# A change to a kernel

A Trainium2 kernel in raw Bass. Each change is traced through the code before it is run; then its result is given, and at the end why.

## The inputs

From the reference program:

~~~python
kernel_name = 'mk_flamingo_gated_d1_seqx_r8_a998d9'
~~~

The reference program's inputs, by name, type and shape:

~~~text
x: float32 [4, 256, 256]
ctx_1024: float32 [4, 256, 128]
g_xattn: float32 [1]
g_ffn: float32 [1]
L0_xattn_in_proj_w: float32 [256, 128]
L0_xattn_conv_w: float32 [256, 4]
L0_xattn_conv_b: float32 [256]
L0_xattn_x_proj_w: float32 [40, 256]
L0_xattn_dt_proj_w: float32 [256, 8]
L0_xattn_dt_proj_b: float32 [256]
L0_xattn_A_log: float32 [256, 16]
L0_xattn_D: float32 [256]
L0_ffn_gate_w: float32 [256, 8]
L0_ffn_w0: float32 [8, 256, 512]
L0_ffn_w1: float32 [8, 256, 512]
L0_ffn_wo: float32 [8, 512, 256]
L0_ffn_decoder_segment_ids: int32 [4, 256]
L0_ffn_decoder_positions: int32 [4, 256]
~~~

## The kernel

This version passes the check below. Parts that the changes do not touch are left out, as marked.

~~~python
from contextlib import ExitStack
import numpy as np
import concourse.bass as bass
from concourse import mybir
F32 = mybir.dt.float32
F32R = mybir.dt.float32r
I32 = mybir.dt.int32
U32 = mybir.dt.uint32
ALU = mybir.AluOpType
ACT = mybir.ActivationFunctionType
AX_X = mybir.AxisListType.X
P = 128
B, L, DX = 4, 256, 256
DM, DI, DS, DC, DR = 128, 256, 16, 4, 8
E, MH, TOPK = 8, 512, 2
TOK = B * L
NBLK = TOK // P
NQ = 2
# ... lines 19 to 21 left out
NT = NQ * DS * 2
SLOTS = (TOK * TOPK - E) // P + E
# ... lines 24 to 28 left out
ADD_NEXT_AT = 59
ROUTER_AT, LOGITS_AT, STATS_AT = 57, 60, (56, 57, 59)
RAW_AT, LOW_AT, ROOT_AT = 4, 3, 62
UNROLL = 6
WARM = 1
# ... lines 34 to 42 stand in the diff
RING = 4
C_RING = 4
def build(nc, x, ctx_1024, g_xattn, g_ffn, in_proj_w, conv_w, conv_b, x_proj_w, dt_proj_w, dt_proj_b,
          A_log, D, gate_w, w0, w1, wo, out):
    stack = ExitStack()
    with stack:
        def sb(name, shape, dt=F32):
            return stack.enter_context(nc.sbuf_tensor(name, shape, dt))
        def sem(name):
# ... lines 52 to 62 left out
        ctx_sb = early_part(NBLK * DM).rearrange("p (t d) -> p t d", t=NBLK)
# ... lines 64 to 80 left out
        zs = in_WO(2).rearrange("p e k n -> p (e k n)").rearrange("p (t d) -> p t d", t=NBLK)
        C_rep = in_WO(3).rearrange("p e k n -> p (e k n)").rearrange("p (r t) -> p r t", r=C_RING)
# ... lines 83 to 91 left out
        xn = u[:, :, :, :].rearrange("p q h t -> p (q h t)").rearrange("p (t d) -> p t d", t=NBLK)
        at_xs = nc.sbuf_base
        xs = sb("xs", [P, NBLK, DX])
        x_cols = xs[:, :, :].rearrange("p t (d k) -> p t k d", k=2)
        z_cols = zs.rearrange("p t (l r) -> p t r l", r=2)
        ident = sb("ident", [P, P])
        ones = sb("ones", [P, P])
        scaled_id = sb("scaled_id", [P, P])
        mean_mat = sb("mean_mat", [P, P])
        before = sb("before", [P, P])
# ... lines 102 to 110 left out
        stats = sb("stats", [P, 2, NBLK, 6])
        mv = sb("mv", [P, 2, NBLK, 2])
        vare = sb("vare", [P, 2, NBLK])
        std = sb("std", [P, 2, NBLK])
        rstd = sb("rstd", [P, 2, NBLK])
# ... lines 116 to 120 left out
        ended = lg[:, 0:SLOTS * E].rearrange("p (s e) -> p s e", e=E)
        gc, gc_gz = sb("gc", [P, 2, E]), sb("gc_gz", [P, 2, E])
        base = sb("base", [P, NBLK, E])
        logits = sb("logits", [P, NBLK, E])
        top = sb("top", [P, NBLK, 8])
        topi = sb("topi", [P, NBLK, 8], U32)
# ... lines 127 to 129 left out
        spare_id = sb("spare_id", [P, 1])
        hot = sb("hot", [P, NQ, TOPK, QBLK, E])
        mask = sb("mask", [P, E, NBLK])
        rank = sb("rank", [P, NBLK, E])
        carry = sb("carry", [P, E, NBLK])
        upto = sb("upto", [P, E, NBLK])
        iota_k = sb("iota_k", [P, E, NBLK])
        over = sb("over", [P, E, NBLK])
        tiles = sb("tiles", [P, E])
        tile_end = sb("tile_end", [P, E])
        first_slot = sb("first_slot", [P, E])
        iota_s = sb("iota_s", [P, SLOTS, E])
        iota_c = sb("iota_c", [P, 1, COLS])
        slot_f = sb("slot_f", [P, SLOTS])
        slot_tab = sb("slot_tab", [P, SLOTS], I32)
# ... lines 145 to 151 left out
        spare = sb("spare", [P, COLS])
        y_at = sb("y_at", [P, COLS], U32)
        x_at = sb("x_at", [P, COLS], U32)
        gap = sb("gap", [P, NBLK])
        egap = sb("egap", [P, NBLK])
        eden = sb("eden", [P, NBLK])
        wts = sb("wts", [P, NQ, TOPK, QBLK])
        w_at = sb("w_at", [P, COLS])
# ... lines 160 to 166 left out
        slot_w = overlay("slot_w", [P, 2, NQ * TOPK * QBLK, COLS], at_dA)
        w_hi, w_lo = (overlay(name, [P, NQ * TOPK * QBLK], at_dA + (6 + i) * 512) for i, name in enumerate(("w_hi", "w_lo")))
        slot_id = overlay("slot_id", [P, NQ * TOPK * QBLK, COLS], at_hC + 2 * DX * 4)
# ... lines 170 to 175 left out
        W0_hi, W1_hi = overlay("W0_hi", [P, E, 2, MH], at_W0_hi), overlay("W1_hi", [P, E, 2, MH], at_W1_hi)
# ... lines 177 to 179 left out
        PD = [stack.enter_context(nc.psum_tensor(f"PD{i}", [P, 512], F32)) for i in range(2)]
        PU = [stack.enter_context(nc.psum_tensor(f"PU{i}", [P, 512], F32)) for i in range(2)]
        PY = stack.enter_context(nc.psum_tensor("PY", [P, 2, QT], F32))
        PZ = [stack.enter_context(nc.psum_tensor(f"PZ{i}", [P, 512], F32)) for i in range(2)]
        bank = [PD[0][:, :], PD[1][:, :], PU[0][:, :], PU[1][:, :], PY[:, 0, :], PY[:, 1, :], PZ[0][:, :], PZ[1][:, :]]
        xprojT_ps = [bank[3][:, h * 64:h * 64 + DR + 2 * DS] for h in range(2)]
        dtwT_ps = [bank[3][0:DR, (h + 1) * P:(h + 2) * P] for h in range(2)]
        gc_ps = bank[3][:, 3 * P:3 * P + 2 * E]
        dt_w_ps = bank[6]
        inwT_ps = bank[0][:, 0:2 * P]
        XI = {(0, 0): bank[0], (1, 0): bank[2], (1, 1): bank[5]}
        CONV = bank[1]
        DRAW = [bank[i] for i in (6, 7, 6, 7)]
# ... lines 193 to 200 stand in the diff
        tapw_ok, ctxT_ps, ctxT_ok, ctxT_act, tapT_ps, tapT_ok = map(sem, ("tapw_ok", "ctxT_ps", "ctxT_ok", "ctxT_act", "tapT_ps", "tapT_ok"))
        smallT_ps, small_ok, Aexp_ok, Aneg_ok, sel_ok = map(sem, ("smallT_ps", "small_ok", "Aexp_ok", "Aneg_ok", "sel_ok"))
        tanh_ok, stats_ok, ln_var, rstd_ok, nmr_ok, zs_ok = map(sem, ("tanh_ok", "stats_ok", "ln_var", "rstd_ok", "nmr_ok", "zs_ok"))
        inwT_ps_ok, inwT_ok, xi_ps = map(sem, ("inwT_ps_ok", "inwT_ok", "xi_ps"))
        taps_ok = {(q, h): sem(f"taps_ok{q}{h}") for q, h in ((0, 0), (1, 0), (1, 1))}
        conv_ps, u_ok, xd_ps, dt_ok, bc_hi, bc_lo, draw_ps, abs_ok, relu_ok, sp_exp_ok, sp_ln_ok, one_plus, rest_ok = map(
            sem, ("conv_ps", "u_ok", "xd_ps", "dt_ok", "bc_hi", "bc_lo", "draw_ps", "abs_ok", "relu_ok", "sp_exp_ok", "sp_ln_ok",
                  "one_plus", "rest_ok"))
        delta_ok, du_ok = sem("delta_ok"), sem("du_ok")
        delta_ps, delta_copied, du_pool = map(sem, ("delta_ps", "delta_copied", "du_pool"))
        dec_clear, b_ps, c_ps, c_ok = sem("dec_clear"), sem("b_ps"), sem("c_ps"), sem("c_ok")
        diag_ok, gz_ok, x2_ps, logits_ok = sem("diag_ok"), sem("gz_ok"), sem("x2_ps"), sem("logits_ok")
        exp_done, dbu_done, scan_done, hc_done, y_done = map(sem, ("exp_done", "dbu_done", "scan_done", "hc_done", "y_done"))
        row_f_ok = sem("row_f_ok")
        x_stored, row_hot_ok, slot_id_ok, table_ps, y_at_ok, x_at_ok = map(
            sem, ("x_stored", "row_hot_ok", "slot_id_ok", "table_ps", "y_at_ok", "x_at_ok"))
        x2_ok, stats2_ok, ln_var2, rstd2_ok, nmr2_ok, xn_ok, logit_ps = map(
            sem, ("x2_ok", "stats2_ok", "ln_var2", "rstd2_ok", "nmr2_ok", "xn_ok", "logit_ps"))
        gc_ok, xT_turned, xT_kept, base_ps, base_kept = map(
            sem, ("gc_ok", "xT_turned", "xT_kept", "base_ps", "base_kept"))
# ... lines 221 to 227 stand in the diff
        dtwT_ok, dt_w_made, dt_w_ok, first_tap, base_ok = map(sem, ("dtwT_ok", "dt_w_made", "dt_w_ok", "first_tap", "base_ok"))
        relu_act, tap_act, gate_ps, gc_gz_ok, gz_id_ok = map(sem, ("relu_act", "tap_act", "gate_ps", "gc_gz_ok", "gz_id_ok"))
        x_in = [sem("x_in0"), sem("x_in1")]
        xT_ps, xT_ok, g_ps, u_ps, silu_ok, hid_ok, hidT_ps, hidT_ok, hidT_split, WO_ok, WO_split, y_ps, y_sb = map(
            sem, ("xT_ps", "xT_ok", "g_ps", "u_ps", "silu_ok", "hid_ok", "hidT_ps", "hidT_ok", "hidT_split", "WO_ok", "WO_split",
                  "y_ps", "y_sb"))
        y_out = [sem("y_out0"), sem("y_out1")]
        slot_hot_ok, wts_ok, slot_w_ok, w_at_ps, w_at_ok = map(sem, ("slot_hot_ok", "wts_ok", "slot_w_ok", "w_at_ps", "w_at_ok"))
        stored = sem("stored")
        block = stack.enter_context(nc.Block())
        u_made = (1, 3, 2, 4)
        def whole_part(i):
            w, e, k = SPLITS[i]
            return (W0, W1)[w][:, e, k, :]
        def hi_part(i):
            w, e, k = SPLITS[i]
            return (W0_hi, W1_hi)[w][:, e, k, :]
        def lo_part(i):
            w, e, k = SPLITS[i]
            return (W0_lo, W1_lo)[w][:, e, k, :]
        @block.sync
        def _(sp):
# ... lines 250 to 256 left out
            for i, gv in enumerate((g_xattn, g_ffn)):
                sp.dma_start(gates[:, i:i + 1], gv.rearrange("(a n) -> a n", a=1).to_broadcast((P, 1))).then_inc(ld["gates"], 16)
# ... lines 259 to 278 left out
            sp.wait_ge(hc_done, NT - 1)
            sp.wait_ge(exp_done, NT)
            sp.wait_ge(dbu_done, NT)
            load_WO(0)
            load_WO(1)
            sp.wait_ge(last_hc, 1)
# ... lines 285 to 290 left out
            for i in range(2):
                sp.wait_ge(y_out[i], 16 * ((SLOTS + 1 - i) // 2))
        @block.gpsimd
        def _(pool):
            pool.memset(ident[:, :], 0.0).then_inc(consts, 1)
            pool.wait_ge(consts, 1)
            pool.affine_select(out=ident[:, :], in_=ident[:, :], compare_op=ALU.not_equal, fill=1.0, base=0,
# ... lines 298 to 300 left out
            pool.tensor_tensor(sel[:, :], ident[:, BC_HI:BC_HI + 2 * DS], ident[:, BC_LO:BC_LO + 2 * DS], ALU.add).then_inc(sel_ok, 1)
            pool.memset(ones[:, :], 1.0).then_inc(consts, 1)
# ... lines 303 to 326 left out
            for h in range(2):
                pool.tensor_scalar(diag_D[:, h, :], ident[:, :], cols[:, 2, h:h + 1], None, ALU.mult).then_inc(diag_ok, 1)
            pool.wait_ge(tanh_ok, 1)
            pool.tensor_scalar(scaled_id[:, :], ident[:, :], tg[:, 0:1], None, ALU.mult).then_inc(gz_id_ok, 1)
            pool.wait_ge(gc_ok, 1)
            pool.tensor_scalar(gc_gz[:, :, :], gc[:, :, :], tg[:, 0:1], None, ALU.mult).then_inc(gc_gz_ok, 1)
            pool.wait_ge(Aexp_ok, 1)
            pool.tensor_scalar(Aneg[:, :, :], Aneg[:, :, :], -1.0, None, ALU.mult).then_inc(Aneg_ok, 1)
            def drive_input(c):
                pool.wait_ge(delta_copied, c)
                pool.wait_ge(u_ok, 2 * NQ)
                pool.tensor_tensor(du[c], delta[c], u[:, c // 2, c % 2, :], ALU.mult).then_inc(du_pool, 1)
# ... lines 339 to 341 left out
            def times_C(at, end):
                for n in range(at, end):
                    pair = n // 2
                    pool.wait_ge(c_ok, pair + 1)
# ... lines 346 to 348 left out
                    pool.tensor_tensor(hC[:, n % 2, :], states[:, n % RING, :], C_rep[:, pair % C_RING, :], ALU.mult).then_inc(hc_done, 1)
# ... lines 350 to 362 left out
            pool.wait_ge(x_at_ok, 1)
            def x_gather(s):
                if s >= 2:
                    pool.wait_ge(xT_ps, s - 1)
                pool.indirect_dma_start(out=x_tile[s % 2], out_offset=None, in_=x_rows,
                                        in_offset=bass.IndirectOffsetOnAxis(ap=x_at[:, s:s + 1], axis=0)).then_inc(x_in[s % 2], 16)
# ... lines 369 to 371 left out
            for s in range(SLOTS):
# ... lines 373 to 377 left out
                pool.indirect_dma_start(out=out, out_offset=bass.IndirectOffsetOnAxis(ap=y_at[:, s:s + 1], axis=0),
                                        in_=y_tile[s % 2], in_offset=None, compute_op=ALU.add).then_inc(y_out[s % 2], 16)
        @block.scalar
        def _(act):
# ... lines 382 to 388 left out
            act.activation(inwT, inwT_ps, ACT.Copy).then_inc(inwT_ok, 1)
            act.wait_ge(ctxT_ps, 2 * QB * NQ)
            act.wait_ge(ctxT_ok, 1)
            act.activation(ctxT[:, QB:, DC - 1:].rearrange("p b (l r) -> p b r l", r=2),
                           bank[5].rearrange("p (b r l) -> p b r l", b=QB, r=2), ACT.Copy).then_inc(ctxT_act, 1)
            act.wait_ge(tapT_ps, 1)
            act.activation(tapwT[:, 1, :, :].rearrange("p k e -> p (k e)"), bank[7], ACT.Copy).then_inc(tapT_ok, 1)
            act.wait_ge(ld["convw"], 16)
            def start_taps(h):
                act.wait_ge(xi_ps, h + 2)
                act.activation(u[:, 1, h, :], XI[1, h], ACT.Copy, scale=convw[:, h, DC - 1:DC]).then_inc(tap_act, 1)
            def root_first(q):
# ... lines 401 to 404 left out
                act.activation(rstd[:, 0, cut], std[:, 0, cut], ACT.Exp, scale=-0.5).then_inc(rstd_ok, 1)
            root_first(0)
            act.wait_ge(xi_ps, 1)
            act.activation(u[:, 0, 0, :], XI[0, 0], ACT.Copy, scale=convw[:, 0, DC - 1:DC]).then_inc(first_tap, 1)
# ... lines 409 to 412 left out
            act.activation(dt_w.rearrange("p h e -> p (h e)"), dt_w_ps, ACT.Copy).then_inc(dt_w_ok, 1)
            def normed(blocks):
                act.wait_ge(nmr2_ok, blocks[-1] // QBLK + 1)
                for i in blocks:
                    act.activation(xn[:, i, :], xs[:, i, :], ACT.Identity, bias=nmr[:, i:i + 1],
                                   scale=rstd[:, 1, i:i + 1]).then_inc(xn_ok, 1)
            def x2_out(b):
                act.wait_ge(x2_ps, b + 1)
                act.activation(xs[:, 2 * b:2 * b + 2, :].rearrange("p t d -> p (t d)"), PZ[b % QB][:, :], ACT.Copy).then_inc(x2_ok, 1)
            def delta_out(c):
                act.wait_ge(delta_ps, c)
                act.activation(delta[c], DRAW[c], ACT.Copy).then_inc(delta_copied, 1)
            def x_out(q):
                for k in range(2):
# ... lines 427 to 429 left out
                    act.activation(xT[:, k, :], PZ[k][:, :], ACT.Copy).then_inc(xT_kept, 1)
            def base_out(q):
                act.wait_ge(base_ps, q + 1)
                act.activation(base[:, q * QBLK:(q + 1) * QBLK, :].rearrange("p t e -> p (t e)"), PZ[0][:, 0:QBLK * E], ACT.Copy).then_inc(base_kept, 1)
            def upper(i):
                act.activation(hi_part(i), whole_part(i), ACT.Copy).then_inc(W_hi_ok, 1)
# ... lines 436 to 443 left out
            def silu_z(i):
                act.activation(zs[:, i, :], xs[:, i, :], ACT.Silu, bias=nmr[:, i:i + 1],
                               scale=rstd[:, 0, i:i + 1]).then_inc(zs_ok, 1)
# ... lines 447 to 470 left out
                if c >= 2:
                    act.wait_ge(rest_ok, c + 1)
                act.activation(sp_ln[c], sp_exp[c], ACT.Ln, bias=1.0).then_inc(sp_ln_ok, 1)
            def rows_hi(q):
# ... lines 475 to 480 stand in the diff
                    if n in X_OUT_AT:
                        x_out(X_OUT_AT.index(n))
                    if n in BASE_OUT_AT:
# ... lines 484 to 490 left out
                    if n in SPLIT_AT:
                        if n == SPLIT_AT[0]:
                            act.wait_ge(ld["w1"], 16 * E)
                        if SPLITS[SPLIT_AT.index(n)] == (0, 0, 0):
                            act.wait_ge(ld["w0"], 16 * E)
                            act.wait_ge(delta_copied, 3)
                            act.wait_ge(one_plus, 2 * NQ)
# ... lines 498 to 509 stand in the diff
                    if n >= 2:
                        act.wait_ge(scan_done, n - 1)
# ... lines 512 to 517 stand in the diff
                act.activation(std[:, 1, cut], vare[:, 1, cut], ACT.Ln).then_inc(ln_var2, 1)
                act.wait_ge(ln_var2, q + 1)
                act.activation(rstd[:, 1, cut], std[:, 1, cut], ACT.Exp, scale=-0.5).then_inc(rstd2_ok, 1)
            act.preload_act_table_set("natural_log_exp_and_others")
# ... lines 522 to 556 left out
            decay(16, NT)
            act.wait_ge(exp_done, NT)
            act.preload_act_table_set("silu_and_others")
            for i in (QBLK, QBLK + 2, QBLK + 1, QBLK + 3):
                silu_z(i)
            act.preload_act_table_set("natural_log_exp_and_others")
# ... lines 563 to 578 stand in the diff
            act.preload_act_table_set("silu_and_others")
            act.wait_ge(ld["wo"], 16 * E)
            act.wait_ge(x_stored, 16 * NQ)
            act.wait_ge(stored, 16 * NQ)
            def xT_out(s, i):
# ... lines 584 to 586 left out
                act.activation(xT_hi[i].rearrange("p k t -> p (k t)"), bank[6][:, i * DX:(i + 1) * DX], ACT.Copy).then_inc(xT_ok, 1)
            def silu(s, i):
# ... lines 589 to 591 left out
                act.activation(hid[:, i, :], bank[i][:, :], ACT.Silu).then_inc(silu_ok, 1)
            def hidT_out(s, i):
# ... lines 594 to 596 left out
                act.activation(hidT_hi[:, :, :].rearrange("p k t -> p (k t)"), bank[4 + i], ACT.Copy).then_inc(hidT_ok, 1)
            def WO_out(s, i):
                expert = act.value_load(slot_tab[0:1, bass.ds(s, 1)], min_val=0, max_val=E - 1)
                if not (isinstance(s, int) and s < 2):
                    act.wait_ge(y_ps, s - 1)
                for h in range(2):
                    cut = slice(2 * h, 2 * h + 2)
                    act.activation(WO_hi[i][:, cut, :].rearrange("p k n -> p (k n)"),
                                   WO[:, bass.ds(expert, 1), cut, :].rearrange("p o k n -> p (o k n)"), ACT.Copy).then_inc(WO_ok, 1)
            def y_out_of_bank(s, i, reused):
# ... lines 607 to 609 left out
                act.activation(y_tile[i], bank[7][:, i * DX:(i + 1) * DX], ACT.Copy,
                               scale=w_at[:, bass.ds(s, 1)]).then_inc(y_sb, 1)
            def expert_tile(s, i, reused):
                hidT_out(s, i)
                if not (isinstance(s, int) and s + 2 >= SLOTS):
# ... lines 615 to 617 left out
                if not (isinstance(s, int) and s + 1 >= SLOTS):
                    silu(s + 1, 1 - i)
                    WO_out(s + 1, 1 - i)
            act.wait_ge(slots_ok, 1)
# ... lines 622 to 628 left out
            with act.Fori(2, (SLOTS - 3) // 2) as t:
                for i in range(2):
                    expert_tile(2 * t + i, i, 16 * t + 16 * (i - 1))
            for s in range(SLOTS - 3, SLOTS - 1):
                expert_tile(s, s % 2, 16 * ((s - 1) // 2))
            y_out_of_bank(SLOTS - 2, SLOTS % 2, 16 * ((SLOTS - 2) // 2))
            hidT_out(SLOTS - 1, (SLOTS - 1) % 2)
            y_out_of_bank(SLOTS - 1, (SLOTS - 1) % 2, 16 * ((SLOTS - 1) // 2))
        @block.tensor
        def _(pe):
            pe.wait_ge(consts, 2)
            for _ in range(4):
                pe.matmul(bank[3][:, 0:P], ident[:, :], ident[:, :], start=True, stop=True)
            pe.wait_ge(consts, 3)
            for _ in range(2):
                pe.matmul(bank[3], ident[:, :], BC[:, 0, :].bitcast(F32), start=True, stop=True)
            pe.wait_ge(ld["ctx"], 16)
            for t in range(NBLK):
                pe.transpose(bank[4 + t // 4][:, (t % 4) * P:(t % 4 + 1) * P], ctx_sb[:, t, :], ident[:, :]).then_inc(ctxT_ps, 1)
            pe.wait_ge(ld["inw"], 16)
            for h in range(2):
                mm = pe.transpose(inwT_ps[:, h * P:(h + 1) * P], inw[:, h, :], ident[:, :])
# ... lines 651 to 703 left out
            def spread_B(pair):
                pe.wait_ge(bc_lo, pair // DS + 1)
                if pair:
                    pe.wait_ge(c_ok, pair)
                pe.matmul(BCR[pair % 2], sel[:, pair % DS:pair % DS + 1].to_broadcast((P, P)), BC[:, pair // DS, :], start=True, stop=True).then_inc(b_ps, 1)
            def spread_C(pair):
                pe.wait_ge(bc_lo, pair // DS + 1)
                if pair:
                    pe.wait_ge(dbu_done, 2 * pair)
                pe.matmul(BCR[(pair + 1) % 2], sel[:, DS + pair % DS:DS + pair % DS + 1].to_broadcast((P, P)), BC[:, pair // DS, :], start=True, stop=True).then_inc(c_ps, 1)
            def sum_states(n):
# ... lines 715 to 720 left out
                if n == NT - 1:
                    pe.wait_ge(last_hc, 1)
                else:
                    pe.wait_ge(hc_done, n + 1)
                pe.matmul(PY[:, h, :], ident[:, :], hC[:, n % 2, :], start=False, stop=(m == DS - 1)).then_inc(y_done, 1)
            def through(at, end):
                for n in range(at, end):
                    ahead = n // 2 + 2
                    if ahead < NT // 2 and n % 2 == 0:
                        spread_C(ahead)
                    sum_states(n)
                    if ahead + 1 < NT // 2 and n % 2 == 0:
                        spread_B(ahead + 1)
            def delta_sum(c):
                pe.wait_ge(rest_ok, c + 1)
                pe.wait_ge(neg_ok, 2)
                pe.matmul(DRAW[c], ident[:, :], sp_relu[c], start=True, stop=False)
                pe.matmul(DRAW[c], neg_id[:, :], sp_rest[c], start=False, stop=False)
                pe.wait_ge(sp_ln_ok, c + 1)
                pe.matmul(DRAW[c], ident[:, :], sp_ln[c], start=False, stop=True).then_inc(delta_ps, 1)
            def first_delta_sum(c):
                pe.wait_ge(neg_ok, 2)
                pe.wait_ge(relu_act, c)
                pe.wait_ge(abs_ok, c + 1)
                pe.matmul(DRAW[c], ident[:, :], sp_relu[c], start=True, stop=False)
                pe.wait_ge(sp_ln_ok, c + 1)
                pe.matmul(DRAW[c], ident[:, :], sp_ln[c], start=False, stop=False)
                pe.wait_ge(rest_ok, c + 1)
                pe.matmul(DRAW[c], neg_id[:, :], sp_rest[c], start=False, stop=True).then_inc(delta_ps, 1)
            def turn_x(q):
# ... lines 751 to 754 left out
                for k in range(2):
                    for r in range(QBLK):
                        mm = pe.transpose(PZ[k][:, r * P:(r + 1) * P], x_cols[:, q * QBLK + r, k, :], ident[:, :])
# ... lines 758 to 765 left out
            def add_x(q, r):
# ... lines 767 to 772 left out
                for l in range(2):
                    pe.matmul(PZ[r][:, l * DX:(l + 1) * DX], ident[:, :], xs[:, q * QBLK + 2 * r + l, :], start=(l == 0), stop=False)
# ... lines 775 to 790 left out
                        mm = pe.matmul(LOGITS[q][h][:, at:at + E], z_cols[:, q * QBLK + 2 * (r // 2) + h, r % 2, :],
                                       gc_gz[:, h, :], start=True, stop=True)
                    mm.then_inc(logit_ps, 1)
            def ranks():
# ... lines 795 to 808 stand in the diff
            pe.wait_ge(delta_copied, 1)
            x_dbl(1)
            spread_C(1)
            spread_B(2)
            through(0, RAW_AT)
            pe.wait_ge(bc_lo, 2)
            delta_raw(3)
            through(RAW_AT, SUM_AT[0] + 1)
            delta_sum(2)
            through(SUM_AT[0] + 1, SUM_AT[1] + 1)
            delta_sum(3)
            through(SUM_AT[1] + 1, TURN_X_AT[0] + 1)
            turn_x(0)
            through(TURN_X_AT[0] + 1, BASE_AT[0] + 1)
            base_logits(0)
            through(BASE_AT[0] + 1, TURN_X_AT[1] + 1)
            turn_x(1)
            through(TURN_X_AT[1] + 1, BASE_AT[1] + 1)
            base_logits(1)
            at = BASE_AT[1] + 1
            for r in range(QB):
                through(at, ADD_X_AT[r] + 1)
                add_x(0, r)
                at = ADD_X_AT[r] + 1
            for r in range(QB):
                through(at, ADD_GZ_AT[r] + 1)
                add_gz(0, r)
                at = ADD_GZ_AT[r] + 1
            through(at, ROUTER_AT + 1)
            router(0)
# ... lines 839 to 851 stand in the diff
            pe.wait_ge(W_hi_ok, 1)
            router(1)
            for r in range(QB):
                add_gz(1, r)
            pe.wait_ge(dbu_done, NT)
            pe.wait_ge(c_ok, NT // 2)
            ranks()
            pe.wait_ge(neg_ok, 2)
            pe.wait_ge(gz_ok, 2 * NQ)
            pe.wait_ge(logits_ok, 2 * NQ)
            for j in range(3):
                low_part(j)
            for _ in range(WARM):
                pe.matmul(bank[5], ident[:, :], W1_hi[:, 0, 0, :].bitcast(F32), start=True, stop=True)
            pe.wait_ge(slot_id_ok, 1)
            n = NQ * TOPK * QBLK
            for j in range(n):
                if j % 4 == 0:
                    pe.wait_ge(row_hot_ok, j // 4 + 1)
                mm = pe.matmul(TABLE[:, 0:COLS], row_hot[:, j, :], slot_id[:, j, :], start=(j == 0), stop=(j == n - 1))
            mm.then_inc(table_ps, 1)
            low_part(3)
            pe.wait_ge(slot_w_ok, 2)
            for j in range(n):
                mm = pe.matmul(bank[5][:, 0:2 * COLS].rearrange("p (i s) -> p i s", i=2), row_hot[:, j, :], slot_w[:, :, j, :], start=(j == 0), stop=(j == n - 1))
            mm.then_inc(w_at_ps, 1)
            pe.wait_ge(slots_ok, 1)
            def x_turn(s, i, loaded):
# ... lines 880 to 882 left out
                for k in range(2):
                    mm = pe.transpose(bank[6][:, i * DX + k * P:i * DX + (k + 1) * P], x_tile[i][:, k * P:(k + 1) * P], ident[:, :])
# ... lines 885 to 893 left out
            def gate(s, i, expert):
# ... lines 895 to 897 left out
                product(W0_hi, W0_lo, bank[0:2], i, expert, g_ps, split=s + 1)
            def up(s, i, expert):
                if not (isinstance(s, int) and s < 2):
                    pe.wait_ge(hid_ok, s - 1)
                product(W1_hi, W1_lo, bank[2:4], i, expert, u_ps)
            def hid_turn(s, i):
# ... lines 904 to 908 left out
                for k in range(4):
                    mm = pe.transpose(bank[4 + i][:, k * P:(k + 1) * P], hid[:, i, k * P:(k + 1) * P], ident[:, :])
                mm.then_inc(hidT_ps, 1)
            def down(s, i):
# ... lines 913 to 916 left out
                for n, (x, w) in enumerate(((hidT_hi, WO_hi[i]), (hidT_hi, WO_lo[i]), (hidT_lo, WO_hi[i]))):
# ... lines 918 to 921 left out
                    for k in range(4):
                        mm = pe.matmul(bank[7][:, i * DX:(i + 1) * DX], x[:, k, :], w[:, k, :],
                                       start=(n == 0 and k == 0), stop=(n == 2 and k == 3))
                mm.then_inc(y_ps, 1)
            def expert_of(s):
                return pe.value_load(slot_tab[0:1, bass.ds(s, 1)], min_val=0, max_val=E - 1)
# ... lines 928 to 939 left out
            pe.wait_ge(W_lo_pool, EARLY + len(POOL_SPLITS))
            pe.wait_ge(W_lo_dve, len(DVE_SPLITS))
            pe.wait_ge(W_lo_act, len(PE_SPLITS))
# ... lines 943 to 958 left out
        def _(dve):
# ... lines 960 to 962 left out
            for k in range(DC):
                dve.tensor_scalar(tapw[:, 1, k, :], inw[:, 1, :], convw[:, 1, k:k + 1], None, ALU.mult).then_inc(tapw_ok, 1)
            dve.wait_ge(ctxT_ps, 2 * QB)
            dve.tensor_copy(ctxT[:, 0:QB, DC - 1:].rearrange("p b (l r) -> p b r l", r=2),
                            bank[4].rearrange("p (b r l) -> p b r l", b=QB, r=2)).then_inc(ctxT_ok, 1)
# ... lines 968 to 971 left out
            def first_variance(q):
# ... lines 973 to 978 left out
                dve.tensor_scalar(vare[:, 0, cut], mv[:, 0, cut, 1], EPS, None, ALU.add).then_inc(stats_ok, 1)
            def first_mean(q):
                cut = slice(q * QBLK, (q + 1) * QBLK)
                dve.wait_ge(rstd_ok, q + 1)
                dve.scalar_tensor_tensor(out=nmr[:, cut], in0=mv[:, 0, cut, 0], scalar=-1.0, in1=rstd[:, 0, cut],
                                         op0=ALU.mult, op1=ALU.mult).then_inc(nmr_ok, 1)
            def taps(q, h):
# ... lines 986 to 991 left out
                for back in range(1, DC):
                    if back > 1:
                        dve.wait_ge(taps_ok[q, h], back - 1)
                    if back == 2 and not q:
                        dve.wait_ge(smallT_ps, 1)
                        dve.tensor_copy(dtwT[:, :, :].rearrange("r h e -> r (h e)"), bank[3][0:DR, P:3 * P]).then_inc(dtwT_ok, 1)
                    dve.scalar_tensor_tensor(out=q_u[:, :, back:], in0=xi[:, :, 0:L - back], scalar=convw[:, h, DC - 1 - back:DC - back],
                                             in1=q_u[:, :, back:], op0=ALU.mult, op1=ALU.add).then_inc(taps_ok[q, h], 1)
# ... lines 1000 to 1015 left out
            def relu(c):
                dve.wait_ge(draw_ps, c + 1)
                dve.tensor_scalar(sp_relu[c], DRAW[c], cols[:, 1, c % 2:c % 2 + 1], 0.0, ALU.add, ALU.max).then_inc(relu_ok, 1)
                dve.wait_ge(relu_ok, c + 1)
                dve.scalar_tensor_tensor(out=sp_exp[c], in0=sp_relu[c], scalar=-2.0, in1=DRAW[c], op0=ALU.mult, op1=ALU.add).then_inc(abs_ok, 1)
            def rounding(c):
                if c < 2:
                    dve.wait_ge(sp_exp_ok, c + 1)
                    dve.tensor_scalar(sp_rest[c], sp_exp[c], 1.0, None, ALU.add).then_inc(one_plus, 1)
# ... lines 1025 to 1027 left out
            def delta_sum(c):
                dve.wait_ge(sp_ln_ok, c + 1)
                dve.wait_ge(base_ok, 1)
                dve.tensor_tensor(delta[c], sp_relu[c], sp_ln[c], ALU.add).then_inc(delta_ok, 1)
            def drive_input(c):
# ... lines 1033 to 1036 left out
                dve.tensor_tensor(du[c], delta[c], u[:, c // 2, c % 2, :], ALU.mult).then_inc(du_ok, 1)
# ... lines 1038 to 1048 left out
            def drive(n):
                q, pair, h = n // (2 * DS), n // 2, n % 2
                dve.wait_ge(b_ps, pair + 1)
                dve.wait_ge(du_pool if q else du_ok, h + 1)
                if n >= RING:
                    dve.wait_ge(hc_done, n - RING + 1)
                dve.tensor_tensor(states[:, n % RING, :], BCR[pair % 2], du[2 * q + h], ALU.mult).then_inc(dbu_done, 1)
            def scan(n):
                dve.wait_ge(exp_done, n + 1)
                dve.wait_ge(dbu_done, n + 1)
                dve.tensor_tensor_scan(states[:, n % RING, :], DEC[n % 2], states[:, n % RING, :], 0.0,
                                       ALU.mult, ALU.add).then_inc(scan_done, 1)
            def through(at, end):
                for n in range(at, end):
                    if n + 1 < NT:
                        drive(n + 1)
                    scan(n)
            def gated(q, h):
                it = 2 * q + h
                dve.wait_ge(y_done, NT // NQ * q + 2 * DS - 1 + h)
# ... lines 1069 to 1072 left out
                dve.tensor_tensor(zh, PY[:, h, :].rearrange("p (r l) -> p r l", r=QB), zh, ALU.mult).then_inc(gz_ok, 1)
# ... lines 1074 to 1079 left out
            def variance(q):
# ... lines 1081 to 1086 left out
                dve.tensor_scalar(vare[:, 1, cut], mv[:, 1, cut, 1], EPS, None, ALU.add).then_inc(stats2_ok, 1)
            def normed(q):
                cut = slice(q * QBLK, (q + 1) * QBLK)
                dve.wait_ge(rstd2_ok, q + 1)
                dve.scalar_tensor_tensor(out=nmr[:, cut], in0=mv[:, 1, cut, 0], scalar=-1.0, in1=rstd[:, 1, cut],
                                         op0=ALU.mult, op1=ALU.mult).then_inc(nmr2_ok, 1)
            steps = [0]
            def link(ins):
                ins.then_inc(route, 1)
                steps[0] += 1
                dve.wait_ge(route, steps[0])
# ... lines 1098 to 1103 left out
            def logits_of(q):
                cut = slice(q * QBLK, (q + 1) * QBLK)
                dve.wait_ge(base_kept, q + 1)
                for h in range(2):
# ... lines 1108 to 1110 left out
                    dve.tensor_tensor(logits[:, cut, :].rearrange("p t e -> p (t e)"), LOGITS[q][h][:, h * 64:h * 64 + QBLK * E],
                                      (logits if h else base)[:, cut, :].rearrange("p t e -> p (t e)"), ALU.add).then_inc(logits_ok, 1)
# ... lines 1113 to 1120 left out
            def chosen_two(found):
                which = iota_e[:, :, :].rearrange("p (o t) e -> p o t e", o=1).to_broadcast((P, NQ, QBLK, E))
                need(found)
                for k in range(TOPK):
                    chosen = mark(dve.tensor_tensor(hot[:, :, k, :, :], which, topi[:, :, k:k + 1].rearrange("p (q t) o -> p q t o", q=NQ).to_broadcast((P, NQ, QBLK, E)), ALU.is_equal))
                need(chosen)
                dve.tensor_tensor(mask[:, :, :].rearrange("p e (q t) -> p q t e", q=NQ), hot[:, :, 0, :, :], hot[:, :, 1, :, :], ALU.add).then_inc(mask_ok, 1)
                dve.wait_ge(mask_ok, 1)
                dve.tensor_tensor_scan(upto[:, :, :].rearrange("p e t -> p (e t)"), carry[:, :, :].rearrange("p e t -> p (e t)"),
                                       mask[:, :, :].rearrange("p e t -> p (e t)"), 0.0, ALU.mult, ALU.add).then_inc(mask_sum, 1)
# ... lines 1131 to 1134 left out
            def rows_hot(j):
                rf = row_f[:, :, :, :].rearrange("p q k t -> p (q k t)")[:, 4 * j:4 * j + 4].rearrange("p (n o) -> p n o", o=1).to_broadcast((P, 4, P))
                ri = iota_row[:, :].rearrange("p (o r) -> p o r", o=1).to_broadcast((P, 4, P))
                dve.wait_ge(row_f_ok, 1)
# ... lines 1139 to 1147 stand in the diff
                tiled = mark(dve.tensor_reduce(tiles[:, :], over[:, :, :], AX_X, ALU.add))
                row_stat(7)
                need(tiled)
                ends = mark(dve.tensor_tensor_scan(tile_end[:, :], ones[:, 0:E], tiles[:, :], 0.0, ALU.mult, ALU.add))
                dve.wait_ge(stats2_ok, 2 * QBLK + 1 + QBLK)
                dve.bn_aggr(mv[:, 1, 4, :], stats[:, 1, 4, :]).then_inc(stats2_ok, 1)
                need(ends)
# ... lines 1155 to 1160 stand in the diff
                need(placed)
                at_all = rank[:, :, :].rearrange("p (q t) e -> p q (t e)", q=NQ)
                for k in range(TOPK):
                    chosen = mark(dve.tensor_tensor(picked[:, :, k, :, :].rearrange("p q t e -> p q (t e)"), hot[:, :, k, :, :].rearrange("p q t e -> p q (t e)"), at_all, ALU.mult))
                dve.bn_aggr(mv[:, 1, 7, :], stats[:, 1, 7, :]).then_inc(stats2_ok, 1)
                need(chosen)
                summed = mark(dve.tensor_reduce(rank_f[:, :, :, :].rearrange("p q k t -> p (q k t)"), picked[:, :, :, :, :].rearrange("p q k t e -> p (q k t) e"), AX_X, ALU.add))
                dve.wait_ge(stats2_ok, 2 * QBLK + 1 + 2 * QBLK)
                dve.tensor_scalar(vare[:, 1, QBLK:], mv[:, 1, QBLK:, 1], EPS, None, ALU.add).then_inc(stats2_ok, 1)
# ... lines 1170 to 1172 left out
                in_tile = mark(dve.tensor_scalar(row_i[:, :, :, :], rank_i[:, :, :, :], P - 1, None, ALU.bitwise_and))
                slots = mark(dve.tensor_scalar(tile_i[:, :, :, :], rank_i[:, :, :, :], P.bit_length() - 1, None, ALU.logical_shift_right))
                need(in_tile)
                dve.tensor_copy(row_f[:, :, :, :], row_i[:, :, :, :]).then_inc(row_f_ok, 1)
                need(slots)
# ... lines 1178 to 1191 stand in the diff
            drive_input(1)
            drive(1)
            through(1, LOW_AT)
            rows_lo(1)
# ... lines 1196 to 1198 left out
            through(LOW_AT, 8)
            rounding(2)
            first_mean(1)
            through(8, 14)
            rounding(3)
            through(14, GATE_AT[0])
            gated(0, 0)
            through(GATE_AT[0], GATE_AT[1])
            gated(0, 1)
            through(GATE_AT[1], STATS_AT[0])
            row_stats(0, 0)
            through(STATS_AT[0], STATS_AT[1])
            row_stats(0, 1)
            through(STATS_AT[1], STATS_AT[2])
# ... lines 1213 to 1219 stand in the diff
            dve.tensor_tensor(hC[:, 1, :], states[:, (NT - 1) % RING, :], C_rep[:, (NT // 2 - 1) % C_RING, :], ALU.mult).then_inc(last_hc, 1)
# ... lines 1221 to 1233 stand in the diff
            by_q = lambda t: t[:, :].rearrange("p (q t) -> p q t", q=NQ)
            link(dve.tensor_scalar(wts[:, :, 0, :], by_q(eden), tg[:, 1:2], None, ALU.mult))
            link(dve.tensor_tensor(wts[:, :, 1, :], wts[:, :, 0, :], by_q(egap), ALU.mult))
            of_wts = wts[:, :, :, :].rearrange("p q k t -> p (q k t)")
            dve.tensor_copy(w_hi[:, :], of_wts).then_inc(w_hi_ok, 1)
            dve.wait_ge(w_hi_ok, 1)
# ... lines 1240 to 1260 stand in the diff
                dve.tensor_tensor(xT_lo[i].rearrange("p k t -> p (k t)"), bank[6][:, i * DX:(i + 1) * DX],
                                  xT_hi[i].rearrange("p k t -> p (k t)"), ALU.subtract).then_inc(xT_split, 1)
            def hidden(s, i):
                dve.wait_ge(silu_ok, s + 1)
                dve.wait_ge(u_ps, s + 1)
                dve.tensor_tensor(hid[:, i, :], bank[2 + i][:, :], hid[:, i, :], ALU.mult).then_inc(hid_ok, 1)
            def split_hidT(s, i):
                dve.wait_ge(hidT_ok, s + 1)
                dve.tensor_tensor(hidT_lo[:, :, :].rearrange("p k t -> p (k t)"), bank[4 + i],
                                  hidT_hi[:, :, :].rearrange("p k t -> p (k t)"), ALU.subtract).then_inc(hidT_split, 1)
            def split_WO(s, i):
                expert = dve.value_load(slot_tab[0:1, bass.ds(s, 1)], min_val=0, max_val=E - 1)
# ... lines 1273 to 1280 left out
            dve.tensor_copy(w_at[:, :], bank[5][:, 0:COLS]).then_inc(w_at_ok, 1)
            dve.wait_ge(w_at_ok, 1)
            dve.tensor_tensor(w_at[:, :], w_at[:, :], bank[5][:, COLS:2 * COLS], ALU.add).then_inc(w_at_ok, 1)
            split_x(1, 1)
            hidden(0, 0)
            with dve.Fori(0, (SLOTS - 3) // 2) as t:
# ... lines 1287 to 1292 left out
            for s in range(SLOTS - 3, SLOTS):
                split_WO(s, s % 2)
                split_hidT(s, s % 2)
                if s + 2 < SLOTS:
                    split_x(s + 2, s % 2)
                if s + 1 < SLOTS:
# ... lines 1299 to 1302 left out
def kernel(**inputs):
# ... lines 1304 to 1311 left out
    out = nc.dram_tensor("out", (TOK + P, DX), F32, kind="ExternalOutput").ap()
    build(nc, *args, out)
    result = run_bass_kernel_spmd(nc, [arrays], core_ids=[0])
    return result.results[0]["out"][:TOK].reshape(B, L, DX)
~~~

## The check

Each version is built for the chip and then run in the instruction-level simulator with its race detector on. The run must end, and the outputs must be finite and agree with the reference within bounds. A version can fail by a data race, a semaphore race, a deadlock, NaN or inf, wrong values, a read of memory that it has not written, or a refusal by the build. The simulator fills memory that was never written with NaN and refuses most reads of bytes that still belong to an earlier tile.

## Change 1, to the kernel above

~~~diff
--- before.py
+++ after.py
@@ -34,9 +34,9 @@
 SPLITS = tuple((w, e, k) for w, experts in ((1, range(6)), (0, range(E)), (1, range(6, E))) for e in experts for k in range(2))
 SPLIT_AT = tuple(range(4, 58, 3))
 EARLY = len(SPLIT_AT)
-UPPER_AT = (56, 57, 59, 60, 62)
-POOL_SPLITS = tuple(range(EARLY, EARLY + 4)) + tuple(range(EARLY + 9, EARLY + 12))
-PE_SPLITS = tuple(range(EARLY + 5, EARLY + 9))
+UPPER_AT = (50, 53, 56, 57, 59, 60, 62)
+POOL_SPLITS = tuple(range(EARLY, EARLY + 4)) + tuple(range(EARLY + 5, EARLY + 8))
+PE_SPLITS = tuple(range(EARLY + 8, EARLY + 12))
 DVE_SPLITS = (EARLY + 4,) + tuple(range(EARLY + 12, len(SPLITS)))
 COLS = SLOTS + SLOTS % 2
 BC_HI, BC_LO = 32, 64
@@ -193,8 +193,9 @@
         XD = [bank[i][0:BC_LO + 2 * DS, :] for i in (4, 7)]
         DEC, BCR = bank[0:2], bank[2:4]
         LOGITS, RANKS = ((bank[7], bank[7]), (bank[0], bank[1])), bank[2]
+        COUNT = bank[5]
         TABLE = bank[3]
-        SPLIT = [bank[i] for i in (4, 0, 1, 4)]
+        SPLIT = [bank[i] for i in (4, 0, 1, 7)]
         x_rows = nc.dram_tensor("x_rows", [TOK, DX], F32, kind="Internal").ap()
         ld = {n: sem("ld_" + n) for n in ("ctx", "inw", "convw", "small", "cols", "gate", "A", "x0", "x1", "gates", "w0", "w1", "wo")}
         consts = sem("consts")
@@ -221,7 +222,7 @@
         route, mask_ok, rank_ps, egap_ok, slots_ok = map(
             sem, ("route", "mask_ok", "rank_ps", "egap_ok", "slots_ok"))
         W_hi_ok, W_lo_pool, W_lo_dve, xT_split = map(sem, ("W_hi_ok", "W_lo_pool", "W_lo_dve", "xT_split"))
-        W_lo_ps, W_lo_act, last_hc, mask_sum = map(sem, ("W_lo_ps", "W_lo_act", "last_hc", "mask_sum"))
+        W_lo_ps, W_lo_act, last_hc, mask_sum, count_ps = map(sem, ("W_lo_ps", "W_lo_act", "last_hc", "mask_sum", "count_ps"))
         w_hi_ok, w_lo_ok = sem("w_hi_ok"), sem("w_lo_ok")
         gap_ok = sem("gap_ok")
         neg_ok = sem("neg_ok")
@@ -475,6 +476,11 @@
                 act.wait_ge(xd_ps, q + 1)
                 act.wait_ge(consts, 3)
                 act.activation(BC[0:BC_LO + 2 * DS, q, :], XD[q], ACT.Copy).then_inc(bc_hi, 1)
+            def keep_C(pair):
+                act.wait_ge(c_ps, pair + 1)
+                if pair >= C_RING:
+                    act.wait_ge(hc_done, 2 * (pair - C_RING + 1))
+                act.activation(C_rep[:, pair % C_RING, :], BCR[(pair + 1) % 2], ACT.Copy).then_inc(c_ok, 1)
             def decay(at, end):
                 for n in range(at, end):
                     q, pair, h = n // (2 * DS), n // 2, n % 2
@@ -498,12 +504,9 @@
                         upper(SPLIT_AT.index(n))
                     if n in UPPER_AT:
                         upper(EARLY + UPPER_AT.index(n))
-                    if h == 0:
-                        act.wait_ge(c_ps, pair + 1)
-                        if pair >= C_RING:
-                            act.wait_ge(hc_done, 2 * (pair - C_RING + 1))
-                        act.activation(C_rep[:, pair % C_RING, :], BCR[(pair + 1) % 2], ACT.Copy).then_inc(c_ok, 1)
-                    if n:
+                    if h == 0 and n:
+                        keep_C(pair)
+                    if q or h:
                         act.wait_ge(delta_copied, 2 * q + h)
                     else:
                         act.wait_ge(delta_ok, 1)
@@ -512,6 +515,8 @@
                     act.activation(DEC[n % 2].rearrange("p (b l) -> p b l", b=QB)[:, :, 1:L],
                                    delta[2 * q + h].rearrange("p (b l) -> p b l", b=QB)[:, :, 1:L],
                                    ACT.Exp, scale=Aneg[:, h, pair % DS:pair % DS + 1]).then_inc(exp_done, 1)
+                    if n == 0:
+                        keep_C(pair)
             def root(q):
                 cut = slice(q * QBLK, (q + 1) * QBLK)
                 act.wait_ge(stats2_ok, (q + 1) * (2 * QBLK + 1))
@@ -563,16 +568,16 @@
             act.wait_ge(b_ps, NT // 2)
             act.wait_ge(c_ps, NT // 2)
             normed(range(QBLK))
+            for i in range(EARLY + len(UPPER_AT), EARLY + 9):
+                upper(i)
             x2_out(2)
             x2_out(3)
-            for i in range(EARLY + len(UPPER_AT), EARLY + 9):
+            for i in range(EARLY + 9, len(SPLITS)):
                 upper(i)
             root(1)
             normed(range(QBLK, NBLK))
             act.wait_ge(gap_ok, 1)
             act.activation(egap[:, :], gap[:, :], ACT.Exp).then_inc(egap_ok, 1)
-            for i in range(EARLY + 9, len(SPLITS)):
-                upper(i)
             for j in range(len(PE_SPLITS)):
                 act.wait_ge(W_lo_ps, j + 1)
                 act.activation(lo_part(PE_SPLITS[j]), SPLIT[j], ACT.Copy).then_inc(W_lo_act, 1)
@@ -795,14 +800,14 @@
                 pe.wait_ge(mask_ok, 1)
                 pe.matmul(RANKS[:, 0:E * NBLK], before[:, :], mask[:, :, :].rearrange("p e t -> p (e t)"), start=True, stop=False)
                 pe.wait_ge(mask_sum, 1)
-                pe.matmul(RANKS[:, 0:E * NBLK], ones[:, :], upto[:, :, :].rearrange("p e t -> p (e t)"), start=False, stop=False)
-                pe.matmul(RANKS[:, E * NBLK:E * NBLK + E], ones[:, :], upto[:, :, NBLK - 1], start=False, stop=True).then_inc(rank_ps, 1)
+                pe.matmul(COUNT[:, 0:E], ones[:, :], upto[:, :, NBLK - 1], start=True, stop=True).then_inc(count_ps, 1)
+                pe.matmul(RANKS[:, 0:E * NBLK], ones[:, :], upto[:, :, :].rearrange("p e t -> p (e t)"), start=False, stop=True).then_inc(rank_ps, 1)
             pe.wait_ge(sel_ok, 1)
             pe.wait_ge(consts, 7)
             spread_B(0)
-            first_delta_sum(1)
             pe.wait_ge(gc_ok, 1)
             spread_C(0)
+            first_delta_sum(1)
             spread_B(1)
             pe.wait_ge(relu_ok, 1)
             delta_raw(2)
@@ -839,13 +844,12 @@
             at = ROUTER_AT + 1
             through(at, ADD_NEXT_AT + 1)
             add_x(1, 0)
-            through(ADD_NEXT_AT + 1, NT)
+            through(ADD_NEXT_AT + 1, NT - 2)
             add_x(1, 1)
+            through(NT - 2, NT)
             def low_part(j):
                 i = PE_SPLITS[j]
                 pe.wait_ge(W_hi_ok, i + 1)
-                if j >= 3:
-                    pe.wait_ge(W_lo_act, j - 2)
                 pe.matmul(SPLIT[j], ident[:, :], whole_part(i), start=True, stop=False)
                 pe.matmul(SPLIT[j], neg_id[:, :], hi_part(i).bitcast(F32), start=False, stop=True).then_inc(W_lo_ps, 1)
             pe.wait_ge(scan_done, NT)
@@ -1139,9 +1143,9 @@
                 dve.tensor_tensor(row_hot[:, 4 * j:4 * j + 4, :], ri, rf, ALU.is_equal).then_inc(row_hot_ok, 1)
             def places():
                 n = NQ * TOPK * QBLK
-                dve.wait_ge(rank_ps, 1)
+                dve.wait_ge(count_ps, 1)
                 dve.wait_ge(consts, 16)
-                count = RANKS[:, E * NBLK:E * NBLK + E].rearrange("p (e o) -> p e o", o=1).to_broadcast((P, E, NBLK))
+                count = COUNT[:, 0:E].rearrange("p (e o) -> p e o", o=1).to_broadcast((P, E, NBLK))
                 exceeded = mark(dve.tensor_tensor(over[:, :, :], count, iota_k[:, :, :], ALU.is_gt))
                 row_stat(6)
                 need(exceeded)
@@ -1155,6 +1159,7 @@
                 starts = mark(dve.tensor_tensor(first_slot[:, :], tile_end[:, :], tiles[:, :], ALU.subtract))
                 dve.bn_aggr(mv[:, 1, 5, :], stats[:, 1, 5, :]).then_inc(stats2_ok, 1)
                 need(starts)
+                dve.wait_ge(rank_ps, 1)
                 placed = mark(dve.scalar_tensor_tensor(out=rank[:, :, :].rearrange("p t e -> p e t"), in0=first_slot[:, :].rearrange("p (e o) -> p e o", o=1).to_broadcast((P, E, NBLK)),
                                                        scalar=float(P), in1=RANKS[:, 0:E * NBLK].rearrange("p (e t) -> p e t", e=E), op0=ALU.mult, op1=ALU.add))
                 dve.bn_aggr(mv[:, 1, 6, :], stats[:, 1, 6, :]).then_inc(stats2_ok, 1)
@@ -1178,14 +1183,14 @@
                 link(dve.tensor_copy(slot_of[:, :], tile_i[:, :, :, :].rearrange("p q k t -> p (q k t)")))
                 wide = lambda t: t.rearrange("p (n o) -> p n o", o=1).to_broadcast((P, n, COLS))
                 dve.tensor_tensor(slot_w[:, 0, :, :], iota_c[:, :, :].to_broadcast((P, n, COLS)), wide(slot_of[:, :]), ALU.is_equal).then_inc(slot_hot_ok, 1)
+                normed(1)
+                dve.wait_ge(rstd2_ok, NQ)
+                dve.tensor_tensor(gap[:, :], gap[:, :], rstd[:, 1, :], ALU.mult).then_inc(gap_ok, 1)
                 rows_hot(0)
                 dve.wait_ge(slot_hot_ok, 1)
                 dve.tensor_tensor(slot_id[:, :, :], slot_w[:, 0, :, :].bitcast(F32), wide(result_id[:, :, :, :].rearrange("p q k t -> p (q k t)")), ALU.mult).then_inc(slot_id_ok, 1)
                 for j in range(1, 4):
                     rows_hot(j)
-                normed(1)
-                dve.wait_ge(rstd2_ok, NQ)
-                dve.tensor_tensor(gap[:, :], gap[:, :], rstd[:, 1, :], ALU.mult).then_inc(gap_ok, 1)
             drive(0)
             scan(0)
             first_stat(QBLK + 1)
@@ -1213,7 +1218,9 @@
             variance(0)
             through(STATS_AT[2], LOGITS_AT)
             logits_of(0)
-            through(LOGITS_AT, NT)
+            through(LOGITS_AT, NT - 1)
+            normed(0)
+            through(NT - 1, NT)
             dve.wait_ge(c_ok, NT // 2)
             dve.wait_ge(y_done, NT - 2)
             dve.wait_ge(scan_done, NT)
@@ -1221,13 +1228,23 @@
             best_two(0)
             gated(1, 0)
             gated(1, 1)
-            normed(0)
             lower(DVE_SPLITS[:1])
             logits_of(1)
             chosen_two(best_two(1))
             link(dve.tensor_tensor(gap[:, :], top[:, :, 1], top[:, :, 0], ALU.subtract))
             row_stats(1, 0)
             places()
+            link(dve.tensor_tensor(ended[:, :, :], iota_s[:, :, :],
+                                   tile_end[:, :].rearrange("p (o e) -> p o e", o=1).to_broadcast((P, SLOTS, E)), ALU.is_ge))
+            link(dve.tensor_reduce(slot_f[:, :], ended[:, :, :], AX_X, ALU.add))
+            link(dve.tensor_scalar(slot_f[:, :], slot_f[:, :], float(E - 1), None, ALU.min))
+            dve.tensor_copy(slot_tab[:, :], slot_f[:, :]).then_inc(slots_ok, 1)
+            dve.wait_ge(table_ps, 1)
+            link(dve.tensor_scalar(spare[:, :], TABLE[:, 0:COLS], 0.0, spare_id[:, 0:1], ALU.is_equal, ALU.mult))
+            dve.scalar_tensor_tensor(out=y_at[:, :], in0=TABLE[:, 0:COLS], scalar=-1.0, in1=spare[:, :],
+                                     op0=ALU.add, op1=ALU.add).then_inc(y_at_ok, 1)
+            dve.wait_ge(y_at_ok, 1)
+            dve.tensor_scalar(x_at[:, :], y_at[:, :], TOK - 1, None, ALU.bitwise_and).then_inc(x_at_ok, 1)
             dve.wait_ge(egap_ok, 1)
             link(dve.tensor_scalar(eden[:, :], egap[:, :], 1.0, None, ALU.add))
             link(dve.reciprocal(eden[:, :], eden[:, :]))
@@ -1240,21 +1257,10 @@
             dve.tensor_tensor(w_lo[:, :], of_wts, w_hi[:, :], ALU.subtract).then_inc(w_lo_ok, 1)
             wide_w = lambda t: t[:, :].bitcast(F32).rearrange("p (n o) -> p n o", o=1).to_broadcast((P, NQ * TOPK * QBLK, COLS))
             hot_w = slot_w[:, 0, :, :].bitcast(F32)
-            dve.wait_ge(table_ps, 1)
-            link(dve.tensor_scalar(spare[:, :], TABLE[:, 0:COLS], 0.0, spare_id[:, 0:1], ALU.is_equal, ALU.mult))
-            dve.scalar_tensor_tensor(out=y_at[:, :], in0=TABLE[:, 0:COLS], scalar=-1.0, in1=spare[:, :],
-                                     op0=ALU.add, op1=ALU.add).then_inc(y_at_ok, 1)
-            dve.wait_ge(y_at_ok, 1)
-            dve.tensor_scalar(x_at[:, :], y_at[:, :], TOK - 1, None, ALU.bitwise_and).then_inc(x_at_ok, 1)
             dve.wait_ge(w_lo_ok, 1)
             dve.tensor_tensor(slot_w[:, 1, :, :], hot_w, wide_w(w_lo), ALU.mult).then_inc(slot_w_ok, 1)
             dve.wait_ge(slot_w_ok, 1)
             dve.tensor_tensor(slot_w[:, 0, :, :], hot_w, wide_w(w_hi), ALU.mult).then_inc(slot_w_ok, 1)
-            link(dve.tensor_tensor(ended[:, :, :], iota_s[:, :, :],
-                                   tile_end[:, :].rearrange("p (o e) -> p o e", o=1).to_broadcast((P, SLOTS, E)), ALU.is_ge))
-            link(dve.tensor_reduce(slot_f[:, :], ended[:, :, :], AX_X, ALU.add))
-            link(dve.tensor_scalar(slot_f[:, :], slot_f[:, :], float(E - 1), None, ALU.min))
-            dve.tensor_copy(slot_tab[:, :], slot_f[:, :]).then_inc(slots_ok, 1)
             lower(DVE_SPLITS[1:])
             def split_x(s, i):
                 dve.wait_ge(xT_ok, s + 1)
~~~

### Trace

1. The diff, hunk by hunk.
 - Constants: `UPPER_AT` gains 50 and 53. `POOL_SPLITS` and `PE_SPLITS` are re-cut.
 - Banks: new `COUNT = bank[5]`. `SPLIT[3]` moves from bank 4 to bank 7.
 - Semaphore: new `count_ps`.
 - ACT: `keep_C` is factored out of `decay`. For n = 0 it follows the exponential, and the delta wait is keyed on `q or h`.
 - ACT tail: the `upper` calls move ahead of `x2_out(2)` and `root(1)`.
 - PE `ranks`: the count matmul goes to `COUNT`, and `upto` now closes the RANKS group.
 - PE start: `spread_C(0)` precedes `first_delta_sum(1)`.
 - PE end: `add_x(1, 1)` precedes states 62 and 63. `low_part` loses its `W_lo_act` wait.
 - DVE `places`: waits `count_ps`, reads `COUNT`, waits `rank_ps` later, and calls `normed(1)` and the gap product earlier.
 - DVE main: `normed(0)` comes before scan 63; the `ended`/`slot_tab` chain and the TABLE reads move up.

2. Splits. `tuple(range(4, 58, 3))` has 18 entries, so EARLY = 18. `len(SPLITS)` = 32. Pool takes 18..21 and 23..25, PE takes 26..29, DVE takes 22, 30, 31. Every index from 18 to 31 occurs once. `upper` still runs in ascending order: seven in `decay` (18..24), then range(25, 27), then range(27, 32). So `W_hi_ok >= i + 1` still means part i is copied.

3. `keep_C(0)` after the first exponential: can it deadlock? PE `spread_B(1)` waits `c_ok` 1. ACT reaches that increment after exp 0, which waits `delta_ok` 1. `delta_ok` comes from DVE `delta_sum(0)`, which waits `sp_ln_ok` 1 and `base_ok`; neither printed wait names a PE step after `spread_B(1)`. `first_delta_sum(1)` waits on `neg_ok`, `relu_act`, `abs_ok`, `sp_ln_ok` and `rest_ok`, none of which needs `c_ok` in the printed lines. For n = 2 the old test waited `delta_copied` 0, and the new one waits `delta_ok` 1, already met. No cycle appears.

4. `normed(0)` before scan 63 waits `rstd2_ok` 1 from `root(0)`. With ROOT_AT = 62, ACT reaches it inside `decay`; its inputs are the stats closed by `variance(0)` at 59. DVE has by then issued scans up to 62, so ACT is not held by a later scan. `add_x(1, 1)` on PE before state 62 writes `PZ[1]`, bank 7. Its waits are left out; the earlier users, `x2_out(1)` and `logits_of(0)`, precede `LOGITS_AT` = 60 on their engines and need no sum of states 62 or 63.

5. `SPLIT[3]` in bank 7: is the bank free at `low_part(3)`? It waits `W_hi_ok` 30. ACT issues `upper(29)` after `x2_out(3)`, which reads `PZ[1]`, and the Trainium skill states that the ScalarE queue is strict FIFO. The removed `W_lo_act` wait guarded bank 4, which j = 3 no longer uses. This closes for bank 7.

6. `normed(1)` earlier in `places` needs `rstd2_ok` 2. ACT `root(1)` waits `stats2_ok` 18, whose last increment is the `vare` write earlier in `places`. Ahead of it, ACT needs `x2_out(3)`, hence PE `add_gz(1, 1)`, which precedes `ranks()`. No cycle.

7. RANKS and COUNT start flags. `before @ mask` opens bank 2, `upto` closes it. The count matmul between them has `start=True` in bank 5. By the Trainium skill's PSUM page a first matmul clears the bits of its own 2 KiB bank only, so the open RANKS group keeps its sum. The values are as before.

8. Is bank 5 free when COUNT is written? Bank 5 is `PY[:, 1, :]`, last read by `gated(1, 1)` on DVE. The count matmul waits `mask_sum` 1, from a DVE instruction queued after `gated(1, 1)`, itself behind waits on DVE. That side closes.

9. Is bank 5 left alone until DVE has read COUNT? The reader is `exceeded = mark(dve.tensor_tensor(over[:, :, :], count, iota_k[:, :, :], ALU.is_gt))`, after `dve.wait_ge(count_ps, 1)`. On PE, following `ranks()`:
 `pe.wait_ge(neg_ok, 2)`, `pe.wait_ge(gz_ok, 2 * NQ)`, `pe.wait_ge(logits_ok, 2 * NQ)`, then `low_part(0..2)`, then
 `pe.matmul(bank[5], ident[:, :], W1_hi[:, 0, 0, :].bitcast(F32), start=True, stop=True)`.
 WARM = 1, so this runs once and overwrites all 512 columns, columns 0:E included. The wait `slot_id_ok` stands after it, not before.

10. Could a wait among those imply that the COUNT read is finished? `neg_ok` serves the negated identity used by earlier sums. `gz_ok` 4 comes from `gated(1, 1)`, and `logits_ok` 4 from `logits_of(1)`; both are DVE steps before `chosen_two`, so before `mask_ok`. The three `low_part` calls wait `W_hi_ok` 27, 28 and 29. ACT issues `upper(26)` before `x2_out(2)`, and `upper(27)`, `upper(28)` after `x2_out(3)` but before `root(1)`; the latter two depend on PE's `add_gz(1, r)`, and none of the three on DVE's `places`. No wait covers `exceeded`.

11. Size of the window. PE issues count, `upto`, six 512-column matmuls, then the warm one, while DVE starts its read on `count_ps`. The read may well finish in time, so values may survive, but nothing orders the write after it. Before the change the count was in bank 2, which the warm matmul does not touch; bank 5 was then guarded by `gz_ok`, and that sufficed. Now the same line is a write-after-read on COUNT from another engine, in the same bank and quadrants.

12. Remaining moves. RANKS, bank 2, is read after `rank_ps`; PE next writes bank 2 in `up`, behind `slots_ok`, which follows `places` on DVE. TABLE reads follow `table_ps` as before. The weight matmul into bank 5 waits `slot_w_ok` 2, after `places`. These close.

13. Forecast. Steps 2 to 8 and 12 show nothing that stops the run or alters a value. Steps 9 to 11 give one unordered pair: PE's warm matmul into bank 5 against DVE's read of COUNT. The lack of order holds on every schedule, so the race detector should report a data race.

Verdict before the run: it fails with a data race (chance of passing: 8 in 100).

### Result

The version failed with a data race.

~~~text
PsumBankConflict: PSUM bank conflict (core 0): PE WRITE(PY) and the earlier DVE READ(PY) both use PSUM bank 5, partitions 0-31, and nothing orders them: the earlier instruction is DVE instruction #228 and engine PE is only synchronized with DVE instructions through #224.
Prior Instruction I-3658 : DVE TensorTensor wait:S[consts]>=16 out=[dt.float32@over_set:[[64, 128], [1, 64]]] in=[dt.float32@PY_set+512:[[1024, 128], [1, 8], [0, 8]], dt.float32@iota_k_set:[[64, 128], [1, 64]]] op=AluOpType.is_gt  update:S[route]++1
Current Instruction I-2069 :  PE Matmult out=[dt.float32@PY_set+512:[[1024, 128], [1, 512]]] in=[dt.float32@W1_hi_63_set:[[8192, 128], [1, 512]], dt.float32@ident_set:[[128, 128], [1, 128]]] start_tensor_calc=True stop_tensor_calc=True tile_size=(128, 128) tile_position=(0, 0) 
~~~

## Trying a fix

Step 9 already found this fault. The message's earlier read, DVE instruction #228 with `op=AluOpType.is_gt`, is `exceeded`; the write is the warm matmul into bank 5. PE is synchronized with DVE only through #224. A repair can order the pair or separate their banks; bank 3 is already free there.

~~~diff
--- before.py
+++ after.py
@@ -867,5 +867,5 @@
                 low_part(j)
             for _ in range(WARM):
-                pe.matmul(bank[5], ident[:, :], W1_hi[:, 0, 0, :].bitcast(F32), start=True, stop=True)
+                pe.matmul(TABLE, ident[:, :], W1_hi[:, 0, 0, :].bitcast(F32), start=True, stop=True)
             pe.wait_ge(slot_id_ok, 1)
             n = NQ * TOPK * QBLK
~~~

The warm matmul leaves COUNT alone. Bank 3 was `BCR[1]`; its DVE and ACT readers are covered by `dbu_done` NT and `c_ok` NT // 2, both awaited before `ranks()`. The table group starts later on PE with `start=True`, so the warm result never enters it. The later weight group in bank 5 waits `slot_w_ok` 2, after the count read. No wait is added, so no deadlock. The earlier `slots_ok` could still expose a hidden overlay race, likely in left-out lines. Chance of passing: 82 in 100.

The patched version passed the check.

The run confirms that sending the warm matmul to bank 3 removes the reported conflict; the patched version was not run on a chip. The patch cures the fault: the throwaway write no longer touches the bank that holds the counts. It adds no wait and gives up no part of the change. The forecast's overlay race behind the earlier `slots_ok` was a guess at left-out lines, and the check reports none.

## Why change 1 failed

The rule comes from the PSUM page of the Trainium skill: two engines on one bank and quadrant must be ordered, whether or not they touch the same bytes.

By the same page, an overlap on a chip raises `PSUM_COLLISION` with wrong reads, and a late read would take weights for counts; not run there.

The trace in hindsight. The forecast was right, and for the reported cause. Step 9 decided it, with step 10 showing that no wait covers `exceeded`. Step 2 is false on the order of `upper`: `SPLIT_AT` still holds 52 and 55, so with 50 and 53 in `UPPER_AT` ACT runs `upper(18)` before `upper(16)` and `upper(19)` before `upper(17)`. So `W_hi_ok >= i + 1` no longer means that part i is copied for parts 16 and 17; it holds for the others, among them the parts that `low_part` waits for. The patched version keeps this order and passes, so it is not the reported fault.

Step 4 rested on left-out lines: the waits in `add_x` and where `x2_out(1)` is called. Steps 3 and 10 leaned on unprinted lines too, such as where `neg_ok` is raised. The patched version keeps the new `add_x` place, the `keep_C` move, the earlier `normed` calls and `SPLIT[3]` in bank 7, and passes, so the simulator raises no objection to those together; no run tested any of them alone.

To carry over. When a value moves to another PSUM bank, list every other access to the quadrants that it uses there, on all engines and with throwaway warm-up matmuls included. Check that each is ordered against the value's writes and reads on other engines, by a wait or by a chain of waits and queue order.
